# A change to a kernel

A Trainium2 kernel in raw Bass. Each change is traced through the code before it is run; then its result is given, and at the end why.

## The inputs

From the reference program:

~~~python
kernel_name = 'mk_recurrent_d2_jaxref_r8_cf61c7'
~~~

The reference program's inputs, by name, type and shape:

~~~text
L0_attn_x: float32 [1, 1024, 512]
L0_attn_Wqk_w: float32 [128, 512]
L0_attn_Wqk_b: float32 [128]
L0_attn_Wv_w: float32 [64, 512]
L0_attn_Wv_b: float32 [64]
L0_attn_Wo_w: float32 [512, 64]
L0_attn_Wo_b: float32 [512]
L0_ffn_W_base: float32 [512, 512]
L0_ffn_b_base: float32 [512]
L0_ffn_W_router: float32 [8, 512]
L0_ffn_A: float32 [8, 16, 512]
L0_ffn_B: float32 [8, 512, 16]
L1_attn_Wq: float32 [4096, 512]
L1_attn_Wk: float32 [1024, 512]
L1_attn_Wv: float32 [1024, 512]
L1_attn_Wo: float32 [512, 4096]
L1_attn_q_norm_w: float32 [128]
L1_attn_k_norm_w: float32 [128]
L1_ffn_w_up_codes: int32 [704512]
L1_ffn_w_up_absmax: float32 [11008]
L1_ffn_b_up: float32 [1376]
L1_ffn_w_up_lora_a: float32 [512, 16]
L1_ffn_w_up_lora_b: float32 [16, 1376]
L1_ffn_w_down_codes: int32 [704512]
L1_ffn_w_down_absmax: float32 [11008]
L1_ffn_b_down: float32 [512]
L1_ffn_w_down_lora_a: float32 [1376, 16]
L1_ffn_w_down_lora_b: float32 [16, 512]
~~~

## The kernel

This version passes the check below. Parts that the changes do not touch are left out, as marked.

~~~python
import math
import numpy as np
import concourse.bass as bass
from concourse import mybir
from contextlib import ExitStack
F32 = mybir.dt.float32
F32R = mybir.dt.float32r
I32 = mybir.dt.int32
ALU = mybir.AluOpType
ACT = mybir.ActivationFunctionType
AX = mybir.AxisListType
P = 128
TOK, D = 1024, 512
NT, KT = TOK // P, D // P
# ... lines 15 to 18 left out
FT = -(-FF // P)
# ... lines 20 to 60 left out
DQN = 704
# ... lines 62 to 118 left out
def slot_items(n):
# ... lines 120 to 139 left out
    head(0, "S")
    head(1, "S")
# ... lines 142 to 144 left out
    if j % 2 == 0:
        put("IV", when=s2)
        head(2, "S")
        head(1, "EX", "NR")
        keys(0)
        head(3, "S")
# ... lines 151 to 160 left out
    else:
# ... lines 162 to 164 left out
        head(2, "S")
# ... lines 166 to 170 left out
        head(3, "S")
# ... lines 172 to 236 left out
def _tables():
# ... lines 238 to 245 left out
    for n in range(STEPS):
        for x in slot_items(n):
# ... lines 248 to 256 left out
            elif x[0] == "S":
# ... lines 258 to 312 left out
def program(nc, x, w0, w1, codes, absmax, lora, consts, rows, rel, out):
    with ExitStack() as ctx:
        def sb(name, shape, dt=F32):
            return ctx.enter_context(nc.sbuf_tensor(name, shape, dt))
        def sem(name):
            return ctx.enter_context(nc.semaphore(name))
# ... lines 319 to 322 left out
        G = sb("G", [P, NT * D])
# ... lines 324 to 331 left out
        DQ = sb("DQ", [P, 4, DQN])
# ... lines 333 to 341 left out
        SLC = sb("SLC", [P, 4])
# ... lines 343 to 350 left out
        MS = sb("MS", [P, 5])
# ... lines 352 to 354 left out
        LA = DQ[:, :, :].rearrange("p a n -> p (a n)")
# ... lines 356 to 367 left out
        CODES = DQ[:, 0, :].bitcast(I32)
# ... lines 369 to 372 left out
        S = [ctx.enter_context(nc.psum_tensor(f"S{k}", [P, 1024], F32)) for k in range(2)]
        T = [ctx.enter_context(nc.psum_tensor(f"T{k}", [P, 512], F32)) for k in range(2)]
        VB = ctx.enter_context(nc.psum_tensor("VB", [P, 512], F32))
# ... lines 376 to 419 left out
        v_split = sem("v_split")
        squares0 = sem("squares0")
        k0_inv = sem("k0_inv")
        k0_ready = sem("k0_ready")
        squares = sem("squares")
        inv_ready = sem("inv_ready")
        qk_ready = sem("qk_ready")
        var_ready = sem("var_ready")
        rstd_ready = sem("rstd_ready")
        xn_ready = sem("xn_ready")
        tmp_ready = sem("tmp_ready")
        x1_ready = sem("x1_ready")
        row_ready = sem("row_ready")
        row_exp = sem("row_exp")
        y_ready = sem("y_ready")
        y_tanh = sem("y_tanh")
        gate_done = sem("gate_done")
        line = sem("line")
        line_used = sem("line_used")
        dq_selected = sem("dq_selected")
        dq_scaled = sem("dq_scaled")
        fw_high = sem("fw_high")
        fw_split = sem("fw_split")
        x2_ready = sem("x2_ready")
        pad_set = sem("pad_set")
        lora_zero = sem("lora_zero")
        stack_high = sem("stack_high")
        stack_low = sem("stack_low")
        delta_full = sem("delta_full")
        delta_added = sem("delta_added")
        d_full = sem("d_full")
        y_scaled = sem("y_scaled")
        out_done = sem("out_done")
        v_chain = sem("v_chain")
        p_chain = sem("p_chain")
        v_passed = sem("v_passed")
        p_passed = sem("p_passed")
        block = ctx.enter_context(nc.Block())
        def pb(n, a, lo, hi):
            o = a * 512 if n % 2 == 0 else 2048 + a * 1024
            return PBF[:, o + lo:o + hi]
        def kv(group, off, n):
            return R[:, KTR + off:KTR + off + n] if group % 2 == 0 else K2[:, off:off + n]
        def kvf(group, off, n):
            return kv(group, off, n).bitcast(F32)
        def w1_view(kind, k, base):
            a, n = w1_place(kind, k)
            if kind != "K":
                return r(base + a, n)
            return r(base + k * 1536, 1536).rearrange("p (k n) -> p k n", k=2)[:, :, 512:768]
        def raw_view(kind, q):
            v = RAW[:, q % 2, 0:512]
            return v.rearrange("p (k n) -> p k n", k=2) if kind == "K" else v
        def y_psum(u):
            if u in (4, 5):
# ... lines 475 to 480 stand in the diff
            return tile((FW_HI, FW_LO)[half][j])[:, kt * P:(kt + 1) * P]
        def down_weights(half, j):
            return tile((FW_HI, FW_LO)[half][j])[:, 512:1024]
        def delta_bank(j, down):
            return VB if down and j >= 2 else WB
        def r(off, n, p=P):
            return R[0:p, off:off + n]
        def rf(off, n, p=P):
            return R[0:p, off:off + n].bitcast(F32)
        @block.sync
        def _(sp):
            sp.dma_start(C[:, :], consts).then_inc(in_const, 16)
            for t in range(4):
                sp.dma_start(XS[t], x[t * P:(t + 1) * P, :]).then_inc(in_x[t], 16)
            def raw(q, src, rows_=P):
                if q >= 2:
                    sp.wait_ge(split, q - 1)
                n = src.shape[-1]
                sp.dma_start(RAW[0:rows_, q % 2, 0:n], src).then_inc(in_raw[q % 2], 16)
            for q in range(2):
                src, _, _, n = L0_CHUNKS[q]
                raw(q, w0[:, src:src + n])
            sp.dma_start(ROWS, rows).then_inc(in_rows, 16)
            for t in range(4, NT):
                sp.wait_ge(xn_ready, t - 3)
                sp.dma_start(XS[t % 4], x[t * P:(t + 1) * P, :]).then_inc(in_x[t % 4], 16)
                if t >= 5:
                    src, _, _, n = L0_CHUNKS[t - 3]
                    raw(t - 3, w0[:, src:src + n])
            for q in range(5, NL0):
                src, _, _, n = L0_CHUNKS[q]
                raw(q, w0[:, src:src + n])
            sp.dma_start(REL[:, :], rel).then_inc(out_dq, 16)
            def w1_src(kind, g, group, k):
                rows_ = w1[(2 * g + group) * P:(2 * g + group + 1) * P, :] if isinstance(g, int) \
                    else w1[bass.ds(g * (2 * P) + group * P - 1, P + 1), :][1:P + 1, :] if group \
                    else w1[bass.ds(g * (2 * P), P), :]
                if kind == "K":
                    return rows_[:, k * 1536:(k + 1) * 1536].rearrange("p (k n) -> p k n", k=2)[:, :, 512:768]
                a, n = w1_place(kind, k)
                return rows_[:, a:a + n]
            def w1_load(kind, group, k, q):
                q = QL1 + q
                sp.wait_ge(split, q - 1)
                sp.dma_start(raw_view(kind, q), w1_src(kind, 0, group, k)).then_inc(in_raw[q % 2], 16)
            def w1_first(kind, group, k):
                w1_load(kind, group, k, C_PRO[kind, group, k])
            def w1_next(kind, g, i, k):
                n = i if not isinstance(g, int) else LOOP * g + i
                q = QL1 + AT[n, ("CH", kind, k)]
                group = i // NT + {"Q": 1, "K": 1, "W": 0}[kind]
                sp.wait_ge(split, at(g, i, ("CH", kind, k)) + (QL1 - 1))
                sp.dma_start(raw_view(kind, q), w1_src(kind, g, group, k)).then_inc(in_raw[q % 2], 16)
            sp.wait_ge(pv_done, PV_BASE - 1)
            for t in range(4):
# ... lines 536 to 571 left out
            def slot(g, i):
# ... lines 573 to 615 left out
                if jj == 0 and not (isinstance(g, int) and known == 0):
                    sp.wait_ge(dq_scaled, g * 4 + (i // 4 + 1))
                    sp.dma_start(wd_dram[:, bass.ds(g * (4 * DQN) + (i // 4 - 1) * DQN, DQN)], DQ[:, 1, :])\
                        .then_inc(out_dq, 16)
                if jj == 3:
                    sp.wait_ge(dq_selected, g * 4 + i // 4 + 1)
                    sp.dma_start(DQ[:, 3, :], absmax[bass.ds(g * (4 * P) + i // 4 * P, P), :]).then_inc(in_absmax, 16)
            slots(sp, slot)
            sp.wait_ge(t_full, AT[STEPS - 1, "last"] + 1)
            for tt in range(4):
                sp.dma_start(PBF[:, (8 + tt) * D:(9 + tt) * D], x1_dram[tt * P:(tt + 1) * P, :]).then_inc(in_x1[tt], 16)
# ... lines 627 to 630 left out
            sp.dma_start(wd_dram[:, (NDQ - 1) * DQN:NDQ * DQN], DQ[:, 1, :]).then_inc(out_dq, 16)
# ... lines 632 to 641 left out
            for t in range(NT):
                tt = t % 4
                sp.wait_ge(out_done, t + 1)
                sp.dma_start(out[t * P:(t + 1) * P, :], PBF[:, (8 + tt) * D:(9 + tt) * D]).then_inc(out_y[tt], 16)
# ... lines 646 to 650 left out
            for tt in range(4):
                sp.wait_ge(out_y[tt], 32)
        @block.gpsimd
        def _(pool):
# ... lines 655 to 659 left out
            def rstd(t):
                k = t % 2
                hold(pool, var_ready, t + 1, p_passed)
                ch.link(e.tensor_scalar(VE[:, k:k + 1], MV[:, k, 1:2], 1.0, LN_EPS, ALU.mult, ALU.add))
                e.tensor_tensor(RSTD[:, k:k + 1], VE[:, k:k + 1], C[:, C_EXP:C_EXP + 1], ALU.pow).then_inc(rstd_ready, 1)
            def divide(m, a, L, count, scale):
# ... lines 666 to 668 left out
                e.tensor_scalar(pb(m, a, 0, L), pb(m, a, 0, L), RI[:, k:k + 1], scale,
                                ALU.mult, ALU.mult).then_inc(probs_ready, 1)
            def inverse_rms(g, m, count, n):
                k = m % 2
                hold(pool, squares, count, p_passed)
                ch.link(e.tensor_scalar(SQB[:, k, 0:n], SQ[:, k, 0:n], 1.0 / HD, RMS_EPS, ALU.mult, ALU.add))
                ch.link(e.tensor_tensor(SQC[:, k, 0:n], SQB[:, k, 0:n], C[:, C_EXP:C_EXP + n], ALU.pow))
                e.tensor_tensor(INV[:, k, 0:n], SQC[:, k, 0:n], C[:, bass.ds(g * 5 + C_ISL, n)], ALU.mult)\
                    .then_inc(inv_ready, 1)
            def inverse_k(b):
                hold(pool, squares0, b + 1, p_passed)
                ch.link(e.tensor_scalar(SQK[:, 1, b:b + 1], SQK[:, 0, b:b + 1], 1.0 / HD, RMS_EPS, ALU.mult, ALU.add))
# ... lines 681 to 702 left out
            ch.link(e.tensor_tensor(c1, c1, tri, ALU.mult))
            ch.link(e.tensor_tensor(CMP[:, 0, :], CMP[:, 0, :], CMP[:, 1, :], ALU.add))
            w = CMP[:, 0, :].rearrange("p (n j) -> p n j", j=NEXP)
            h4, h2 = (CMP[:, 1, 0:256].rearrange("p (n j) -> p n j", j=4), CMP[:, 1, 256:384].rearrange("p (n j) -> p n j", j=2))
            ch.link(e.tensor_tensor(h4, w[:, :, 0:4], w[:, :, 4:8], ALU.add))
            ch.link(e.tensor_tensor(h2, h4[:, :, 0:2], h4[:, :, 2:4], ALU.add))
            e.tensor_tensor(RT[:, 5, :].rearrange("p (n j) -> p n j", j=1), h2[:, :, 0:1], h2[:, :, 1:2], ALU.add)\
                .then_inc(ranked, 1)
            hold(pool, combine_ready, 1, p_passed)
            for t in range(NT):
                hn = HN[:, t * P:(t + 1) * P].rearrange("p (n r) -> p n r", r=RANK0)
                weight = RT[:, 7, t * NEXP:(t + 1) * NEXP].unsqueeze(2).to_broadcast([P, NEXP, RANK0])
                e.tensor_tensor(hn, hn, weight, ALU.mult).then_inc(hn_ready, 1)
# ... lines 716 to 725 left out
            def add_bias0(t):
                hold(pool, w_free, W_AT["F", t] + 1, p_passed)
                g = G[:, t * D:(t + 1) * D]
                e.tensor_tensor(g, g, ROWS[:, R_BB:R_BB + D], ALU.add).then_inc(y_ready, 1)
            def gate0(t):
                hold(pool, y_tanh, t + 1, p_passed)
                g = G[:, t * D:(t + 1) * D]
                ch.link(e.tensor_tensor(TMP[t % 2], TMP[t % 2], g, ALU.mult))
                e.tensor_tensor(g, g, TMP[t % 2], ALU.add).then_inc(gate_done, 1)
# ... lines 735 to 749 left out
            for t in range(NT + 1):
                if t < NT:
                    hold(pool, tmp_ready, t + 1, p_passed)
                    hold(pool, in_x[t % 4], 16 * (t // 4 + 3), p_passed)
                    e.tensor_tensor(XS[t % 4], XS[t % 4], TMP[t % 4], ALU.add).then_inc(x1_ready, 1)
# ... lines 755 to 807 left out
            def add_x1(u):
                tt = u % 4
                pool.wait_ge(y_scaled, u + 1)
                hold(pool, in_x1[tt], 16 * (u // 4 + 1), p_passed)
                xx = PBF[:, (8 + tt) * D:(9 + tt) * D]
                e.tensor_tensor(xx, xx, G[:, u * D:(u + 1) * D], ALU.add).then_inc(out_done, 1)
# ... lines 814 to 818 left out
        def _(act):
# ... lines 820 to 832 left out
            def qk_halves(i, blk, bank, done):
                if i >= 2:
                    act.wait_ge(t_free, T_A[("QK",) + (QK_FIRST + QK_THEN)[i - 2]] + 1)
                e.activation(TMP[2 + i % 2], bank[:, :], ACT.Identity, bias=BQ[:, blk:blk + 1],
                             scale=MS[:, 2:3] if blk < 2 else MS[:, 4:5]).then_inc(qk_part, 1)
# ... lines 838 to 857 left out
            def exp0(x, p):
# ... lines 859 to 861 left out
                e.activation(PT0[x % 2][:, p * 1024:(p + 1) * 1024], S[p][:, :], ACT.Exp).then_inc(st_exp, 1)
# ... lines 863 to 868 left out
            def tanh0(t):
                act.wait_ge(y_ready, t + 1)
                if t >= 2:
                    act.wait_ge(gate_done, t - 1)
                e.activation(TMP[t % 2], G[:, t * D:(t + 1) * D], ACT.Tanh, scale=0.5).then_inc(y_tanh, 1)
# ... lines 874 to 878 left out
            for x in range(NBX):
                for it in unit_items(x):
# ... lines 881 to 884 left out
                    elif it[0] == "HN":
                        t = it[1]
                        act.wait_ge(w_full, W_AT["F", t] + 1)
                        e.activation(G[:, t * D:(t + 1) * D], WB[:, :], ACT.Copy).then_inc(w_free, 1)
# ... lines 889 to 928 left out
            def high_q(m, tq, bq):
                act.wait_ge(t_full, tq)
                e.activation(r(QT + m % 2 * 1024, 512), bq[:, :], ACT.Copy, scale=QKW[:, 0:1]).then_inc(t_act, 1)
            def high_k(group, b, tk, bk):
                act.wait_ge(t_full, tk)
                e.activation(kv(group, b * P, P), bk[:, 0:P], ACT.Copy, scale=QKW[:, 1:2]).then_inc(t_act, 1)
            def exp1(m, a, L, count):
                act.wait_ge(s_free, count)
                k = m % 2 * 4 + a
                e.activation(pb(m, a, 0, L), pb(m, a, 0, L), ACT.Exp, scale=-1.0, bias=NM[:, k:k + 1],
# ... lines 939 to 962 left out
            def lines(g, i, part):
                jj = i % 4
                todo = {(1, 0): (0, 1), (1, 1): (2,), (2, 0): (3, 4), (2, 1): (5,), (3, 0): (6,), (3, 1): (7,)}
                for ln in todo.get((jj, part), ()):
# ... lines 967 to 976 left out
                    e.activation(DQ[:, to, :], CODES, ACT.Copy, scale=sc, bias=bi).then_inc(line, 1)
            def slot(g, i):
# ... lines 979 to 981 left out
                for it in slot_items(known):
# ... lines 983 to 988 left out
                                     ACT.Copy).then_inc(t_act, 1)
                    elif it[0] == "EX":
                        exp1(i + 1, it[1], L, at(g, i, ("S", it[1])) + (1 - S_PRO))
                    elif it == "PQ":
                        sum_squares(i + 2, at(g, i, "PQ") + 1, None)
                    elif it == "WO":
                        act.wait_ge(t_act, at(g, i, "WO"))
                        act.sem_inc(t_act, 1)
                    elif it == "PKV":
                        squares_k(i + 2, at(g, i, "PKV") + 1, T[AT[known, "PKV"] % 2])
                    elif it == "QK":
                        high_q(i + 2, at(g, i, "QT") + 1, T[AT[known, "QT"] % 2])
                        if (known, "KT") in AT:
                            high_k(i // NT + 1, i % NT, at(g, i, "KT") + 1, T[AT[known, "KT"] % 2])
                    elif it == "E":
                        act.wait_ge(pv_done, at(g, i, ("PV", block_of(i))) + 1)
                        e.activation(r(OT + i % 2 * 1024, 512), VB[:, :], ACT.Copy).then_inc(ot_high, 1)
                    elif it[0] == "CH":
                        kind, c = it[1], it[2]
                        if c == 0 and kind == "Q":
                            act.wait_ge(t_full, at(g, i, "PKV") + 1)
                        elif c == 0 and kind == "K":
                            act.wait_ge(t_full, at(g, i - 1, "PKV") + 1)
                        elif c == 0:
                            act.wait_ge(t_full, at(g, i - 1, "WO") + 1)
                        act.wait_ge(in_raw[(QL1 + AT[known, it]) % 2], raw_count(g, i, it))
                        e.activation(w1_view(kind, c, W_H), raw_view(kind, QL1 + AT[known, it]), ACT.Copy).then_inc(w_high, 1)
                    elif it[0] == "FA":
                        x = it[1]
                        act.wait_ge(t_full, AT[known, it] + 1)
                        dst, n = (AU, 512) if x == 0 else (AD + (x - 1) * 512, min(512, FT * P - (x - 1) * 512))
                        e.activation(r(dst, n, STACK), T[AT[known, it] % 2][0:STACK, 0:n], ACT.Copy).then_inc(t_act, 1)
                    elif it == "FB":
                        act.wait_ge(in_lora, 16 * 12)
                        e.activation(r(BU, FT * P, STACK), RAWF[0:STACK, 0:FT * P], ACT.Copy).then_inc(stack_high, 1)
                        e.activation(r(BD, D, STACK), VSF[0:STACK, :], ACT.Copy).then_inc(stack_high, 1)
                    elif it[0] == "FH":
                        high_tile(it[1])
                    elif it == "UP":
                        relu(0)
                    elif it == "DA":
                        lines(g, i, 0)
                    elif it == "DB":
                        lines(g, i, 1)
            def high_tile(j):
                act.wait_ge(delta_added, 2 * max(j, FT - 1 if j == FT - 2 else 0) + 2)
                e.activation(tile(FW_HI[j]), STAGE[j % 4], ACT.Copy).then_inc(fw_high, 1)
            def relu(u):
                k, j = up_at(u), u % FT
                act.wait_ge(t_full, k + 1)
                if u >= 2:
                    act.wait_ge(t_free, up_at(u - 2) + 1)
                if u == FT - 1:
                    act.wait_ge(pad_set, 1)
                e.activation(PBF[:, 2048 + u % 2 * 512:2560 + u % 2 * 512], T[k % 2][:, :], ACT.Relu,
                             bias=C[:, C_BUP + j:C_BUP + j + 1]).then_inc(t_act, 1)
# ... lines 1045 to 1052 stand in the diff
            act.sem_inc(t_act, 1)
            high_tile(2)
            for u in range(2 * FT):
                for j in DELTA_AT.get(u, ()):
                    high_tile(j)
                if u == FT - 1:
                    for tt in range(4):
                        tanh1(tt)
                if u + 2 < 2 * FT:
                    relu(u + 2)
            for tt in range(4, NT):
                tanh1(tt)
        @block.vector
        def _(dve):
            e = nc.vector
            ch = Tally(dve, v_chain, v_passed)
            def stats(t, src):
                k = t % 2
                ch.link(e.bn_stats(ST[:, k, :], src))
                e.bn_aggr(MV[:, k, :], ST[:, k, :]).then_inc(var_ready, 1)
            def apply(t, src, slot_):
                k = t % 2
                dve.wait_ge(var_ready, t + 1)
                dve.wait_ge(rstd_ready, t + 1)
                e.tensor_scalar(XN[slot_], src, MV[:, k, 0:1], RSTD[:, k:k + 1], ALU.subtract, ALU.mult)\
                    .then_inc(xn_ready, 1)
            def low_xt(k, t):
                dve.wait_ge(t_act, k + 1)
                e.tensor_tensor(XT[:, 1, :, t * P:(t + 1) * P], T[k % 2][:, :].rearrange("p (k n) -> p k n", k=KT),
                                XT[:, 0, :, t * P:(t + 1) * P].bitcast(F32), ALU.subtract).then_inc(t_free, 1)
            dve.wait_ge(in_const, 16)
            ch.done(e.tensor_scalar(QKW[:, 0:1], C[:, C_QKW:C_QKW + 1], 1.0 / math.sqrt(HD), None, ALU.mult))
            e.memset(CMP[:, 0, 0:8], 0.0).then_inc(dq_scaled, 1)
            ch.done(e.tensor_copy(QKW[:, 1:2], C[:, C_QKW + 1:C_QKW + 2]))
            ch.done(e.tensor_scalar(SLC[:, :], C[:, C_SLOPE:C_SLOPE + 4], -1.0, None, ALU.mult))
            lq, lk = C[:, C_MASK + 1:C_MASK + 2], C[:, C_MASK + 3:C_MASK + 4]
            ch.link(e.tensor_tensor(MS[:, 0:1], lq, lk, ALU.mult))
            ch.done(e.tensor_tensor(MS[:, 1:2], C[:, C_MASK:C_MASK + 1], MS[:, 0:1], ALU.add))
            ch.done(e.tensor_tensor(MS[:, 2:3], lq, MS[:, 0:1], ALU.subtract))
            ch.done(e.tensor_tensor(MS[:, 3:4], C[:, C_MASK + 2:C_MASK + 3], MS[:, 0:1], ALU.add))
            e.tensor_tensor(MS[:, 4:5], lk, MS[:, 0:1], ALU.subtract).then_inc(masks_ready, 1)
            ch.settle()
            dve.wait_ge(masks_ready, 1)
            for blk in range(4):
                b = C[:, C_BQK + blk:C_BQK + blk + 1]
                if blk < 2:
                    e.tensor_tensor(BQ[:, blk:blk + 1], b, MS[:, 2:3], ALU.mult).then_inc(masks_ready, 1)
                else:
                    e.scalar_tensor_tensor(BQ[:, blk:blk + 1], b, MS[:, 4:5], MS[:, 0:1], ALU.mult, ALU.add)\
                        .then_inc(masks_ready, 1)
            ch.done(e.memset(SHF, 0.0))
            for t in range(NT + 2):
                if t < NT:
                    dve.wait_ge(in_x[t % 4], 16 * (t // 4 + 1))
                    if t >= 2:
                        dve.wait_ge(xn_ready, t - 1)
# ... lines 1109 to 1115 left out
            def join_parts(i, blk, nt, done):
# ... lines 1117 to 1119 left out
                e.scalar_tensor_tensor(r(dst, 512), rf(PT + i % 2 * 512, 512), high, TMP[2 + i % 2], ALU.mult, ALU.add)\
# ... lines 1121 to 1124 left out
            def var(t):
# ... lines 1126 to 1128 left out
                e.tensor_tensor(VF[:, t, :, 0:E0], T[k % 2][:, 0:64].rearrange("p (h e) -> p h e", h=H0),
                                ROWS[:, R_BV:R_BV + 64].rearrange("p (h e) -> p h e", h=H0), ALU.add)\
                    .then_inc(t_free, 1)
            def max0(x):
                dve.wait_ge(s_full, x + 1)
                e.tensor_reduce(MX[:, x:x + 1], S[x % 2][:, :], AX.X, ALU.max, negate=True).then_inc(max_done, 1)
# ... lines 1135 to 1155 left out
            ch.done(e.tensor_reduce(RT[:, 3, 8:16], by_e(2), AX.X, ALU.add))
# ... lines 1157 to 1161 left out
            ch.done(e.tensor_tensor(by_e(4), by_e(2), over_e(RT[:, 3, 16:24]), ALU.mult))
# ... lines 1163 to 1197 left out
            def add_shift(u):
# ... lines 1199 to 1201 left out
                e.tensor_tensor(r(q, 512), T[k % 2][:, :], rf(q, 512), ALU.add).then_inc(m_free, 1)
# ... lines 1203 to 1206 left out
            def route():
                dve.wait_ge(ranked, 1)
                ch.link(e.scalar_tensor_tensor(RT[:, 6, :], RT[:, 5, :], 1.5, RT[:, 4, :], ALU.is_lt, ALU.mult))
                ch.link(e.tensor_reduce(RT[:, 3, 24:32], by_e(6), AX.X, ALU.add))
                ch.link(e.reciprocal(RT[:, 3, 32:40], RT[:, 3, 24:32]))
                ch.link(e.tensor_tensor(by_e(7), by_e(6), over_e(RT[:, 3, 32:40]), ALU.mult))
                e.tensor_scalar(RT[:, 7, :], RT[:, 7, :], 2.0, None, ALU.mult).then_inc(combine_ready, 1)
# ... lines 1214 to 1231 left out
            for s in range(OUT_STEPS):
                if s < NT:
# ... lines 1234 to 1242 left out
                    e.scalar_tensor_tensor(on[:, :, 0, :], sums[:, :, 0:E0], -1.0 / math.sqrt(H0 * E0), inv,
                                           ALU.mult, ALU.mult).then_inc(on_ready, 1)
                    e.scalar_tensor_tensor(on[:, :, 1, :], sums[:, :, 0:E0], -1.0 / math.sqrt(H0 * E0), inv,
                                           ALU.mult, ALU.mult).then_inc(t_free, 1)
                if 1 <= s <= NT:
# ... lines 1248 to 1253 left out
                    e.scalar_tensor_tensor(r(o + P, P), rf(o, P), C[:, C_MASK + 3:C_MASK + 4], T[k % 2][:, 0:P],
                                           ALU.mult, ALU.subtract).then_inc(t_free, 1)
                if 2 <= s <= NT + 1:
# ... lines 1257 to 1262 left out
                    e.tensor_tensor(tmp, WB[:, :], ROWS[:, R_BO:R_BO + D], ALU.add).then_inc(w_free, 1)
                    dve.wait_ge(w_free, W_OUT + t + 1)
                    e.scalar_tensor_tensor(tmp, tmp, 0.5, G[:, t * D:(t + 1) * D], ALU.mult, ALU.mult)\
# ... lines 1266 to 1285 left out
            def scale_qk(m, icount, tcopy):
                dve.wait_ge(inv_ready, icount)
                k = m % 2
                q = e.tensor_tensor(QN[:, 0:4 * HD].rearrange("p (a n) -> p a n", a=4),
                                    WB[:, :].rearrange("p (a n) -> p a n", a=4),
                                    INV[:, k, 0:4].unsqueeze(2).to_broadcast([P, 4, HD]), ALU.mult)
                q.then_inc(w_free, 1)
                if tcopy is not None:
                    dve.wait_ge(t_free, tcopy)
                    e.tensor_scalar(QN[:, 4 * HD:5 * HD], QN[:, 4 * HD:5 * HD], INV[:, k, 4:5], None, ALU.mult)\
                        .then_inc(qk_ready, 1)
            def low_q(m, tq, bq):
                o = QT + m % 2 * 1024
                dve.wait_ge(t_act, tq)
                e.scalar_tensor_tensor(r(o + 512, 512), bq[:, :], QKW[:, 0:1], rf(o, 512), ALU.mult, ALU.subtract)\
                    .then_inc(t_free, 1)
            def low_k(group, b, tk, bk):
                dve.wait_ge(t_act, tk)
                e.scalar_tensor_tensor(kv(group, TOK + b * P, P), bk[:, 0:P], QKW[:, 1:2], kvf(group, b * P, P),
                                       ALU.mult, ALU.subtract).then_inc(t_free, 1)
            def bias_max(m, a, L, scount, bank):
                hold(dve, s_full, scount, v_passed)
                k = m % 2 * 4 + a
                e.tensor_tensor_reduce(out=pb(m, a, 0, L), in0=bank[:, 0:L], in1=REL[:, TOK - L:TOK],
                                       scale=SLC[:, a:a + 1], scalar=3.0e38, op0=ALU.add, op1=ALU.min,
# ... lines 1311 to 1315 left out
            def clear_output(k):
                ch.done(e.memset(G[:, k * 1024:(k + 1) * 1024], 0.0))
# ... lines 1318 to 1326 left out
            def scale0(b):
                dve.wait_ge(k0_inv, b + 1)
                ch.settle()
                e.tensor_scalar(KN[b % 2], KN[b % 2], SQK[:, 2, b:b + 1], None, ALU.mult).then_inc(k0_ready, 1)
# ... lines 1331 to 1354 left out
            for a in range(4):
                bias_max(0, a, P, S_PRO + a + 1, S[a % 2])
            def combine(g, i, part):
                jj = i % 4
                chunk = g * 4 + i // 4
                if jj == 0 and part == 0 and not (isinstance(g, int) and LOOP * g + i == 0):
                    dve.wait_ge(in_absmax, chunk * 16)
                    e.tensor_tensor(DQ[:, 1, :], DQ[:, 1, :], DQ[:, 3, :], ALU.mult).then_inc(dq_scaled, 1)
                todo = {(1, 0): (1,), (1, 1): (2,), (2, 0): (3,), (2, 1): (5,), (3, 0): (6,), (3, 1): (7,)}
                for ln in todo.get((jj, part), ()):
# ... lines 1365 to 1368 left out
                    e.tensor_tensor(DQ[:, b, :], DQ[:, b, :], DQ[:, 3, :], op).then_inc(line_used, 1)
                if (jj, part) == (3, 1):
                    ch.link(e.tensor_scalar(CODES, CODES, 8, None, ALU.bitwise_and))
                    hold(dve, line_used, chunk * 6 + 6, v_passed)
                    e.copy_predicated(DQ[:, 1, :], CODES, DQ[:, 2, :]).then_inc(dq_selected, 1)
                    dve.wait_ge(dq_selected, chunk + 1)
            def slot(g, i):
# ... lines 1376 to 1378 left out
                for it in slot_items(known):
                    if it[0] == "S":
                        a = it[1]
                        if i % NT == NT - 1 and a == 0:
                            ch.link(e.tensor_scalar(SLC[:, :], C[:, bass.ds(g * 8 + (C_SLOPE + (i // NT + 1) * 4), 4)],
                                                    -1.0, None, ALU.mult))
# ... lines 1385 to 1387 left out
                        bias_max(i + 1, a, L, at(g, i, it) + 1, S[AT[known, it] % 2])
                    elif it[0] == "T":
                        low_pt(at(g, i, it) + 1, None, T[AT[known, it] % 2], AT[i, ("PV", it[1])])
                    elif it == "WO":
# ... lines 1392 to 1394 left out
                        e.tensor_tensor(G[:, t * D:(t + 1) * D], G[:, t * D:(t + 1) * D],
                                        T[AT[known, "WO"] % 2][:, :], ALU.add).then_inc(t_free, 1)
# ... lines 1397 to 1407 left out
                    elif it == "QK":
                        low_q(i + 2, at(g, i, "QT") + 1, T[AT[known, "QT"] % 2])
                        if (known, "KT") in AT:
                            low_k(i // NT + 1, i % NT, at(g, i, "KT") + 1, T[AT[known, "KT"] % 2])
                    elif it == "E":
                        o = OT + i % 2 * 1024
                        dve.wait_ge(ot_high, n0 + 1 + OT_BASE)
                        e.tensor_tensor(r(o + 512, 512), VB[:, :], rf(o, 512), ALU.subtract).then_inc(ot_low, 1)
                    elif it[0] == "CH":
                        kind, c = it[1], it[2]
                        dve.wait_ge(w_high, at(g, i, it) + (QL1 + 1))
                        e.tensor_tensor(w1_view(kind, c, W_L), raw_view(kind, QL1 + AT[known, it]),
                                        w1_view(kind, c, W_H).bitcast(F32), ALU.subtract).then_inc(split, 1)
                    elif it[0] == "FA":
                        x, k = it[1], AT[known, it]
                        dst, n = (AU, 512) if x == 0 else (AD + (x - 1) * 512, min(512, FT * P - (x - 1) * 512))
                        dve.wait_ge(t_act, k + 1)
                        e.tensor_tensor(R[64:STACK, dst:dst + n], T[k % 2][64:STACK, 0:n],
                                        R[64:STACK, dst:dst + n].bitcast(F32), ALU.subtract).then_inc(t_free, 1)
                    elif it == "FB":
                        dve.wait_ge(stack_high, 2)
                        e.tensor_tensor(R[32:64, BU:BU + FT * P], RAWF[32:64, 0:FT * P],
                                        R[32:64, BU:BU + FT * P].bitcast(F32), ALU.subtract).then_inc(stack_low, 1)
                        e.tensor_tensor(R[32:64, BD:BD + D], VSF[32:64, :], R[32:64, BD:BD + D].bitcast(F32),
                                        ALU.subtract).then_inc(stack_low, 1)
                    elif it[0] == "FU":
                        add_delta(it[1], 0)
                    elif it[0] == "FV":
                        add_delta(it[1], 1)
                    elif it == "UP":
                        split_up(0)
                    elif it == "DA":
                        combine(g, i, 0)
                    elif it == "DB":
                        combine(g, i, 1)
            def add_delta(j, down):
                dve.wait_ge(delta_full, 2 * j + down + 1)
                dve.wait_ge(in_fw[j % 4], 16 * (j // 4 + 1))
                half = STAGE[j % 4][:, down * 512:down * 512 + 512]
                e.tensor_tensor(half, half, delta_bank(j, down)[:, :], ALU.add).then_inc(delta_added, 1)
            def split_up(u):
                k, o = up_at(u), X2 + u % 2 * 1024
                src = PBF[:, 2048 + u % 2 * 512:2560 + u % 2 * 512]
                dve.wait_ge(t_act, k + 1)
                if u - 2 == FT - 1:
                    dve.wait_ge(d_full, 4)
                elif u >= 2:
                    dve.wait_ge(x2_ready, down_count(u - 2))
                ch.link(e.tensor_copy(r(o, 512), src))
                e.tensor_tensor(r(o + 512, 512), src, rf(o, 512), ALU.subtract).then_inc(t_free, 1)
            def gate1(u):
                dve.wait_ge(y_tanh, NT + u + 1)
                y = DQ[:, u % 4, 0:D]
                e.scalar_tensor_tensor(y, y, 1.0, y_psum(u), ALU.add, ALU.mult).then_inc(y_ready, 1)
            def result(u):
# ... lines 1463 to 1468 stand in the diff
            add_delta(2, 1)
            dve.wait_ge(t_full, T_LAST + 1)
            dve.wait_ge(t_free, T_LAST)
            e.tensor_tensor(G[:, 4 * D:5 * D], G[:, 4 * D:5 * D], T[T_LAST % 2][:, :], ALU.add).then_inc(t_free, 1)
            for u in range(2 * FT):
                for j in DELTA_AT.get(u, ()):
                    add_delta(j, 0)
                    add_delta(j, 1)
                if u == 0:
                    dve.wait_ge(in_absmax, NDQ * 16)
                    e.tensor_tensor(DQ[:, 1, :], DQ[:, 1, :], DQ[:, 3, :], ALU.mult).then_inc(dq_scaled, 1)
                if u == FT - 1:
                    for tt in range(4):
                        gate1(tt)
                if u + 2 < 2 * FT:
                    split_up(u + 2)
                if u in (FT - 1, FT):
# ... lines 1486 to 1493 stand in the diff
            def mm3(dst, lh, ll, rh, rl, start, stop):
                e.matmul(dst, lh, rh, start=start, stop=False)
                e.matmul(dst, lh, rl, start=False, stop=False)
                return e.matmul(dst, ll, rh, start=False, stop=stop)
            def xt(half, kt, a, n):
                return XT[:, half, kt, a:a + n]
            def ring(k):
                if isinstance(k, int) and k < 2:
                    return
                pe.wait_ge(t_free, k - 1)
            def transpose_x(k, t, count):
                ring(k)
                pe.wait_ge(xn_ready, count)
                for kt in range(KT):
                    last = e.transpose(T[k % 2][:, kt * P:(kt + 1) * P], XN[t % 4][:, kt * P:(kt + 1) * P], IDENT)
                last.then_inc(t_full, 1)
            pe.wait_ge(in_const, 16)
            for t in range(NT):
                transpose_x(T_LN0 + t, t, t + 1)
            def qk(blk, nt):
                k = T_A["QK", blk, nt]
                ring(k)
                for kt in range(KT):
                    c = kt * 512 + blk * P
                    last = mm3(T[k % 2][:, :], r(WQK_H + c, P), r(WQK_L + c, P), xt(0, kt, nt * 512, 512),
                               xt(1, kt, nt * 512, 512), kt == 0, kt == KT - 1)
                last.then_inc(t_full, 1)
            def var(t):
                k = T_A["VAR", t]
                ring(k)
                for kt in range(KT):
                    c = kt * NVAR
                    last = mm3(T[k % 2][:, 0:NVAR], xt(0, kt, t * P, P), xt(1, kt, t * P, P), r(WVAR_H + c, NVAR),
                               r(WVAR_L + c, NVAR), kt == 0, kt == KT - 1)
                last.then_inc(t_full, 1)
            def rows0(u, h):
                b = h * 32
                return slice(b, b + 32), u % 2 * 1024, u // 2 * 512
            def max0(x):
                qb, h = x // HEADS, x % HEADS
                if x >= 2:
                    pe.wait_ge(max_done, x - 1)
                b = slice(h * 32, h * 32 + 32)
                for c in range(2):
                    last = e.matmul(S[x % 2][:, c * 512:(c + 1) * 512], R[b, QS + qb * P:QS + (qb + 1) * P],
                                    R[b, KS + c * 512:KS + (c + 1) * 512], start=True, stop=True)
                last.then_inc(s_full, 1)
            def base(t, kt):
                if kt == 0 and t:
                    pe.wait_ge(w_free, W_AT["F", t])
                c = kt * 512
                mm3(WB[:, :], xt(0, kt, t * P, P), xt(1, kt, t * P, P), r(WBASE_H + c, D), r(WBASE_L + c, D), kt == 0, False)
            pe.wait_ge(split, W0_QK)
            pe.wait_ge(t_free, NT)
            qk(*QK_FIRST[0])
# ... lines 1549 to 1609 left out
            def keys0(x, p):
# ... lines 1611 to 1617 left out
                for h in (2 * p, 2 * p + 1):
                    b, blk, tok = rows0(u, h)
                    kc, qc = KS + blk + kb * P, QS + blk + tok
                    last = e.matmul(S[p][:, h % 2 * 512:(h % 2 + 1) * 512], R[b, kc:kc + P], R[b, qc:qc + 512],
# ... lines 1622 to 1744 left out
            for a in range(4):
                if a < 2:
                    pe.wait_ge(st_exp, 2 * NBX)
                scores1(0, a, P, a - 1 if a >= 2 else None, T_BASE, S[a % 2])
# ... lines 1749 to 1769 left out
            def slot(g, i):
# ... lines 1771 to 1773 left out
                for it in slot_items(known):
                    if it[0] == "S":
# ... lines 1776 to 1781 left out
                        scores1(i + 1, it[1], L, u - (1 + S_PRO), prev, S[AT[known, it] % 2])
# ... lines 1783 to 1799 left out
                        project_q(block_of(i + 2), at(g, i, "PQ"), lambda kt: at(g, loaded, ("CH", "Q", kt)))
                    elif it == "PKV":
                        project_kv(i % NT, at(g, i, "PKV"), T[AT[known, "PKV"] % 2], at(g, i // NT * NT, ("CH", "K", 1)))
                    elif it == "QK":
                        pe.wait_ge(qk_ready, g * LOOP + i + 3)
                        transpose_q(at(g, i, "QT"), T[AT[known, "QT"] % 2])
                        if block_of(i):
                            values1(g, i, block_of(i) - 1)
                        if (known, "KT") in AT:
                            transpose_k(at(g, i, "KT"), T[AT[known, "KT"] % 2], QN[:, 4 * HD:5 * HD])
                    elif it[0] == "FA":
                        x, k = it[1], at(g, i, it)
                        ring(k)
                        if x == 0:
                            pe.wait_ge(in_lora, 16 * 9)
                        first, n = (0, KT) if x == 0 else (KT + (x - 1) * 4, min(4, FT - (x - 1) * 4))
                        for a in range(n):
                            last = e.transpose(T[k % 2][0:STACK, a * P:(a + 1) * P],
                                               RAWF[:, (first + a) * STACK:(first + a + 1) * STACK], IDENT)
                        last.then_inc(t_full, 1)
                    elif it[0] == "FU":
                        delta_up(it[1])
                    elif it[0] == "FV":
                        delta_down(it[1])
                    elif it == "UP":
                        values1(g, i, block_of(i) - 1)
                        up(0)
                    elif it == "E":
                        if known == STEPS - 2:
                            values1(g, i, block_of(i) - 1)
                        values1(g, i, block_of(i))
            def delta_up(j):
                if j == 0:
                    pe.wait_ge(w_free, W_END)
                    pe.wait_ge(stack_low, 2)
                    pe.wait_ge(t_free, AT[STEPS - 4, ("FA", 3)] + 1)
                else:
                    pe.wait_ge(delta_added, 2 * j - (0 if j <= 2 else 1))
                for kt in range(KT):
                    last = e.matmul(WB[:, kt * P:(kt + 1) * P], r(AU + kt * P, P, STACK), r(BU + j * P, P, STACK),
                                    start=True, stop=True)
                last.then_inc(delta_full, 1)
            def delta_down(j):
                if j == 2:
                    pe.wait_ge(ot_low, STEPS + OT_BASE)
                else:
                    pe.wait_ge(delta_added, 2 * j + 1 if j < 2 else 2 * j)
                e.matmul(delta_bank(j, 1)[:, :], r(AD + j * P, P, STACK), r(BD, D, STACK), start=True, stop=True)\
                    .then_inc(delta_full, 1)
            def up(u):
                k, tg, j = up_at(u), u // FT, u % FT
                if tg == 0:
                    pe.wait_ge(fw_split, j + 1)
                ring(k)
                for kt in range(KT):
# ... lines 1855 to 1866 stand in the diff
                        if tt == 2:
                            pe.wait_ge(y_ready, NT + 2)
                    last = mm3(y_psum(tg * 4 + tt), r(o + tt * P, P), r(o + 512 + tt * P, P), down_weights(0, j),
# ... lines 1870 to 1876 stand in the diff
            up(1)
            delta_down(2)
            output1(0, STEPS, STEPS + OT_BASE, T_LAST, T[T_LAST % 2])
            for u in range(2 * FT):
# ... lines 1881 to 1889 stand in the diff
    a = {k: np.asarray(v) for k, v in inputs.items()}
    def tiles(w):
        k = w.shape[0] // P
        return w.reshape(k, P, -1).transpose(1, 0, 2).reshape(P, -1)
    qk = a["L0_attn_Wqk_w"].reshape(H0, E0, 2, D)
    bqk = a["L0_attn_Wqk_b"].reshape(H0, E0, 2)
    stacked, bias = [], []
    for w in range(2):
        q = np.broadcast_to(qk[:, None, :, w, :], (H0, 4, E0, D)).reshape(2 * P, D)
        stacked.append(q)
        bias.append(np.broadcast_to(bqk[:, None, :, w], (H0, 4, E0)).reshape(2, P))
    w_qk = np.concatenate(stacked).T
    w_var = np.concatenate([a["L0_attn_Wv_w"], a["L0_ffn_A"].reshape(NEXP * RANK0, D), a["L0_ffn_W_router"]])
    w_var = np.pad(w_var, ((0, NVAR - len(w_var)), (0, 0))).T
    w_exp = a["L0_ffn_B"].transpose(0, 2, 1).reshape(P, D)
    w_o = np.broadcast_to(a["L0_attn_Wo_w"].T.reshape(H0, 1, E0, D), (H0, 2, E0, D)).reshape(P, D)
    w0 = np.concatenate([tiles(w_qk), tiles(w_var), tiles(a["L0_ffn_W_base"].T), w_exp, w_o], 1)
    wq = a["L1_attn_Wq"].reshape(HKV, GRP * HD, D)
    wk = a["L1_attn_Wk"].reshape(HKV, HD, D)
    wv = a["L1_attn_Wv"].reshape(HKV, HD, D)
    wo = a["L1_attn_Wo"].T.reshape(HKV, GRP * HD, D)
    w1 = np.concatenate([np.concatenate([tiles(np.concatenate([wq[g], wk[g], wv[g]]).T), tiles(wo[g])], 1)
                         for g in range(HKV)])
    pad = FT * P - FF
    def ff_layout(up, down):
        up = np.pad(up.reshape(FF, D), ((0, pad), (0, 0))).reshape(FT, P, KT, P).transpose(3, 0, 2, 1)
        down = np.pad(down.reshape(D, FF), ((0, 0), (0, pad))).reshape(D, FT, P).transpose(2, 1, 0)
        both = np.concatenate([up.reshape(P, FT, D), down], 2).reshape(P, NDQ, DQN)
        return both.transpose(1, 0, 2).reshape(NDQ * P, DQN)
    codes = ff_layout(a["L1_ffn_w_up_codes"], a["L1_ffn_w_down_codes"])
    absmax = ff_layout(np.repeat(a["L1_ffn_w_up_absmax"], 64), np.repeat(a["L1_ffn_w_down_absmax"], 64))
    def wide(w):
        return np.pad(w, ((0, 0), (0, P - w.shape[1])))
    def tall(w):
        return np.pad(w, ((0, P - w.shape[0]), (0, 0)))
    lora = np.concatenate([
        tiles(wide(a["L1_ffn_w_up_lora_a"])), tall(np.pad(a["L1_ffn_w_up_lora_b"], ((0, 0), (0, pad)))),
        tiles(wide(np.pad(a["L1_ffn_w_down_lora_a"], ((0, pad), (0, 0))))),
        tall(np.concatenate([a["L1_ffn_w_down_lora_b"], a["L1_ffn_b_down"][None, :]]))], 1)
    p = np.arange(P)
    e = np.arange(NEXP)
    tri = np.broadcast_to((e[None, :] < e[:, None]).reshape(1, -1), (P, NEXP * NEXP))
    copy = p % 32 // E0
    low_q, low_k = copy >= 2, copy % 2 == 1
    masks = np.stack([1 - 2 * low_q, low_q, 1 - 2 * low_k, low_k], 1)
    heads = HKV * GRP
    start = 2 ** (-2 ** (-(math.log2(heads) - 3)))
    slopes = np.array([start * start ** i for i in range(heads)], np.float32)
    inverse = np.concatenate([(1.0 / slopes.astype(np.float64)).reshape(HKV, GRP), np.ones((HKV, 1))], 1)
    consts = np.concatenate([
        np.eye(P), tri, masks, np.stack([*bias[0], *bias[1]], 1),
        np.stack([a["L1_attn_q_norm_w"], a["L1_attn_k_norm_w"]], 1),
        np.pad(a["L1_ffn_b_up"], (0, pad)).reshape(FT, P).T,
        np.broadcast_to(slopes, (P, heads)), np.broadcast_to(inverse.reshape(1, -1), (P, HKV * 5)),
        np.broadcast_to([-0.5] * 5 + [-1.0] * 4, (P, 9)),
# ... lines 1945 to 1957 left out
~~~

## The check

Each version is built for the chip and then run in the instruction-level simulator with its race detector on. The run must end, and the outputs must be finite and agree with the reference within bounds. A version can fail by a data race, a semaphore race, a deadlock, NaN or inf, wrong values, a read of memory that it has not written, or a refusal by the build. The simulator fills memory that was never written with NaN and refuses most reads of bytes that still belong to an earlier tile. The race detector takes semaphore waits and drains, with what follows from them, as order. Queue order serves between TensorE's matmuls and transposes, except in the row-tile case below; on another engine it does not order a compute instruction's write after an earlier compute instruction's read, whatever the distance. It also counts as data races, when nothing orders them, two engines on one PSUM bank and 32-partition quadrant, reads included; two matmuls from different row tiles of one tiling mode into one bank and quadrant; and two Pool instructions in which different Q7 cores both read or both write the same 16 partitions, the cores being counted from each operand's start partition. A wait on an engine's compute instruction covers its earlier compute instructions. Most reads of SBUF or PSUM bytes last written under another tensor's name are refused, padding included.

## Change 1, to the kernel above

~~~diff
--- before.py
+++ after.py
@@ -475,6 +475,10 @@
                 return (VB, WB)[u - 4][:, :]
             a = u % 4 if u < 4 else u - 6
             return S[a // 2][:, a % 2 * D:(a % 2 + 1) * D]
+        def tanh_out(u):
+            if u < 4:
+                return DQ[:, u, 0:D]
+            return S[1][:, u % 2 * D:(u % 2 + 1) * D] if u < 6 else T[u % 2][:, :]
         def tile(block):
             return R[:, block * 1024:(block + 1) * 1024] if block < 21 else K2[:, (block - 21) * 1024:(block - 20) * 1024]
         def up_weights(half, j, kt):
@@ -1045,8 +1049,8 @@
             def tanh1(u):
                 act.wait_ge(d_full, u + 1)
                 if u >= 4:
-                    act.wait_ge(y_scaled, u - 3)
-                e.activation(DQ[:, u % 4, 0:D], y_psum(u), ACT.Tanh, scale=0.5).then_inc(y_tanh, 1)
+                    act.wait_ge(y_ready, NT + 4)
+                e.activation(tanh_out(u), y_psum(u), ACT.Tanh, scale=0.5).then_inc(y_tanh, 1)
             slots(act, slot)
             relu(1)
             act.wait_ge(t_act, T_LAST)
@@ -1463,6 +1467,15 @@
                 dve.wait_ge(y_ready, NT + u + 1)
                 g = G[:, u * D:(u + 1) * D]
                 e.scalar_tensor_tensor(g, DQ[:, u % 4, 0:D], 0.5, g, ALU.mult, ALU.mult).then_inc(y_scaled, 1)
+            def weigh(u):
+                dve.wait_ge(y_tanh, NT + u + 1)
+                dve.wait_ge(y_scaled, u - 3)
+                e.scalar_tensor_tensor(DQ[:, u % 4, 0:D], y_psum(u), 0.5, G[:, u * D:(u + 1) * D], ALU.mult, ALU.mult)\
+                    .then_inc(y_ready, 1)
+            def gated(u):
+                dve.wait_ge(y_ready, NT + u + 1)
+                e.scalar_tensor_tensor(G[:, u * D:(u + 1) * D], tanh_out(u), 1.0, DQ[:, u % 4, 0:D], ALU.add, ALU.mult)\
+                    .then_inc(y_scaled, 1)
             slots(dve, slot)
             add_delta(2, 0)
             split_up(1)
@@ -1486,8 +1499,8 @@
                     for tt in (0, 1) if u == FT - 1 else (2, 3):
                         result(tt)
             for u in range(4, 8):
-                gate1(u)
-                result(u)
+                weigh(u)
+                gated(u)
         @block.tensor
         def _(pe):
             e = nc.tensor
@@ -1855,12 +1868,12 @@
                     last = mm3(T[k % 2][:, :], up_weights(0, j, kt), up_weights(1, j, kt), xt(0, kt, tg * 512, 512),
                                xt(1, kt, tg * 512, 512), kt == 0, kt == KT - 1)
                 last.then_inc(t_full, 1)
-            def down(u):
+            def down(u, tiles=range(4)):
                 tg, j, o = u // FT, u % FT, X2 + u % 2 * 1024
                 pe.wait_ge(t_free, up_at(u) + 1)
                 if u == 0:
                     pe.wait_ge(s_free, S_END - S_PRO)
-                for tt in range(4):
+                for tt in tiles:
                     if tg and j == 0:
                         if tt == 0:
                             pe.wait_ge(delta_added, 2 * FT)
@@ -1870,7 +1883,7 @@
                                down_weights(1, j), j == 0, j == FT - 1)
                     if j == FT - 1:
                         last.then_inc(d_full, 1)
-                if j < FT - 1:
+                if j < FT - 1 and u < 2 * FT - 2:
                     last.then_inc(x2_ready, 1)
             slots(pe, slot)
             delta_up(2)
@@ -1881,9 +1894,14 @@
                 for j in DELTA_AT.get(u, ()):
                     delta_up(j)
                     delta_down(j)
-                down(u)
+                if u < 2 * FT - 2:
+                    down(u)
                 if u + 2 < 2 * FT:
                     up(u + 2)
+            down(2 * FT - 2, (0, 1, 2))
+            down(2 * FT - 1, (0, 1, 2))
+            down(2 * FT - 2, (3,))
+            down(2 * FT - 1, (3,))
 def kernel(**inputs):
     import concourse.bacc as bacc
     from concourse.bass_utils import run_bass_kernel_spmd
~~~

### Trace

1. The hunks, in order.
 - `tanh_out(u)`: new helper. u<4 gives `DQ[:, u, 0:D]`; u=4,5 gives the halves of `S[1]`; u=6,7 gives `T[0]`, `T[1]`.
 - `tanh1`: for u>=4 the wait `y_scaled >= u-3` becomes `y_ready >= NT+4`, and the output becomes `tanh_out(u)`.
 - `weigh`, `gated`: new VectorE functions on `y_tanh`, `y_scaled`, `y_ready`, `DQ`, `G`, y banks and tanh banks.
 - Vector tail: `gate1`/`result` for u=4..7 become `weigh`/`gated`.
 - `down(u, tiles=range(4))`: loops over the given tiles; `x2_ready` is no longer raised for u >= 2*FT-2.
 - TensorE tail: the last two `down` calls split into tiles 0..2 of both, then tile 3 of both.

2. Map of PSUM. `y_psum`: u=0,1 are the halves of `S[0]`; u=2,3 the halves of `S[1]`; u=4 is `VB`, u=5 is `WB`; u=6,7 use a=u-6, the halves of `S[0]` again. Each half is 512 fp32 = 2 KiB, one bank. So for u=4..7 tanh reads VB, WB, S[0]a, S[0]b and writes S[1]a, S[1]b, T[0], T[1]. No instruction reads and writes one bank.

3. Operand legality. ScalarE reads PSUM and writes fp32 PSUM, which the Trainium skill's PSUM page permits for 4-byte dtypes. `weigh` takes `y_psum(u)` from PSUM and `G` from SBUF; `gated` takes `tanh_out(u)` from PSUM and `DQ` from SBUF. That keeps to the one PSUM tensor input per VectorE instruction that the page allows. Widths are all 512.

4. Can the tanh write into `S[1]` for u=4,5 overtake old readers? `S[1]` was read by ACT in tanh1(2), tanh1(3) and by VectorE in gate1(2), gate1(3). `y_ready` stands at 8 after `add_bias0`; gate1(0..3) lift it to 9..12. The wait is for NT+4=12, raised by gate1(3), which itself waited `y_tanh >= NT+4`. That covers both engines' reads, and TensorE's writes through `d_full`. During the second token group TensorE writes only VB, WB and S[0], so `S[1]` is free.

5. Can tanh(6) or tanh(7) write `T[k]` before the last relu has finished reading it? ACT queue order would not serve for a write after a read. The wait is `d_full >= 7`. That increment is on `down(2*FT-1, (0,1,2))`, tile 2, and `down` begins with `pe.wait_ge(t_free, up_at(u) + 1)`. That count comes from `split_up(2*FT-1)`, which held `dve.wait_ge(t_act, k + 1)`, raised by relu's completion. The chain orders both final relus before the write. `split_up` reads PBF, not T, and no `up` follows 2*FT-1. Earlier T readers, such as the `T_LAST` add into G, lie under lower `t_free` counts. Ordered.

6. `d_full` counting with split tiles. The first group's `down(FT-1)` brings 4. Then `down(2*FT-1, (0,1,2))` gives 5,6,7 and `down(2*FT-1, (3,))` gives 8. These match u+1 for u=4..7. `down(2*FT-2, ...)` has j=FT-2, so it raises no `d_full`.

7. Does the reordering harm accumulation? `start` is j==0 only, so neither late call starts a group. Tiles 0..2 finish in VB, WB, S[0]a; tile 3 gets its FT-2 term, then its FT-1 term, in S[0]b. Each tile has its own bank, so no clearing of bits crosses tiles. The operands are `X2` and `X2+1024`: u=2*FT-2 is even and u=2*FT-1 odd. Both halves stay resident, since the last `split_up` is for 2*FT-1. The weight tiles have no printed later writer.

8. Removed `x2_ready` increment: who needs it? `split_up(u)` waits for `down_count(u-2)`, and the largest u-2 is 2*FT-3. That value is raised by `down(2*FT-3)`, still called in the loop with `u < 2*FT-2`. `down_count` itself is in left-out lines; no printed wait reaches for the dropped count.

9. Concurrency of banks at the tail. While TensorE finishes tile 3 in S[0]b, ACT may do tanh(6): reads S[0]a, writes T[0]. VectorE `weigh(4)` reads VB after `y_tanh >= 13`, so after tanh(4) stopped reading VB. `gated(4)` reads S[1]a while ACT may write S[1]b. `weigh(6)` reads S[0]a after tanh(6); TensorE is at most in S[0]b. `gated(6)` reads T[0] while ACT may write T[1]. Every simultaneous pair is in different banks. tanh(7) waits for `d_full >= 8`, so it does not meet TensorE in S[0]b.

10. DQ reuse. Formerly ACT waited `y_scaled`; now DQ slot u%4 is rewritten by `weigh(u)`. Its old users: tanh1 write, gate1 in place, and `result(u-4)` as reader. `weigh` holds `dve.wait_ge(y_scaled, u - 3)`: u=4 needs 1, raised by result(0); u=7 needs 4, raised by result(3). The wait that left ACT reappears on the new writer.

11. G. `weigh(u)` reads G and `gated(u)` overwrites it. `gated` waits `y_ready >= NT+u+1`, i.e. 13 for u=4, raised by `weigh(4)` itself, so read precedes write. The same wait makes the DQ product visible. The earlier `T_LAST` write to `G[:, 4*D:5*D]` is complete by then: `y_scaled >= 1` comes from a later VectorE instruction, and a wait covers earlier ones. Pool's `add_x1(u)` needs `y_scaled >= u+1`; results give 1..4, gated gives 5..8.

12. Semaphore hygiene. `y_ready` after 8 comes only from VectorE, in queue order: gate1 to 12, weigh to 16. TensorE's wait for `NT + 2` is still met by gate1(1). ACT's wait for 12 cannot be met by a weigh: `weigh(4)` comes after gate1(3) and needs tanh(4). After 8, no two engines feed `y_ready`.

13. Could the tail lock? tanh(4) needs gate1(3), which VectorE issues at u=FT-1, before all `split_up` calls of the last pairs. `weigh(4)` needs tanh(4), which needs `d_full` 5, which needs `split_up(2*FT-1)`, issued at loop trip 2*FT-3. ACT issues relu(2*FT-1) in that same trip, before tanh1(4). No TensorE wait in the tail depends on weigh or gated, so no cycle forms.

14. Values. Before: ((tanh+1)·y)·0.5·g. After: (tanh+1)·(0.5·y·g). Same product, with rounding differences only.

15. Lines 627-641 of the SP tail are not all printed, so a wait there cannot be traced; the totals of `y_scaled`, `y_ready` and `d_full` are unchanged. The riskiest new access is the ACT write into `T[u % 2]`, closed by `d_full` through `pe.wait_ge(t_free, up_at(u) + 1)`. No fault was found; the forecast is that the version passes.

Verdict before the run: it passes the check (chance of passing: 89 in 100).

### Result

The version passed the check. It also gave the right result on a Trainium2 chip.

## Why change 1 passed

A near version failed with a data race:

~~~text
PsumBankConflict: PSUM bank conflict (core 0): DVE READ(VB) and the earlier Activation READ(VB) both use PSUM bank 6, partitions 0-31, and nothing orders them: the earlier instruction is Activation instruction #1523 and engine DVE is only synchronized with Activation instructions through #1522.
Prior Instruction I-5759 : ACT Activation wait:S[y_ready]>=12 out=[dt.float32@S1_set:[[1024, 128], [1, 512]]] in=[dt.float32@VB_set:[[512, 128], [1, 512]], 0, 0.5, 0] func=ActivationFunctionType.Tanh  update:S[y_tanh]++1
[cut]
~~~

From that version to this one:

~~~diff
--- before.py
+++ after.py
@@ -1469,10 +1469,9 @@
                 e.scalar_tensor_tensor(g, DQ[:, u % 4, 0:D], 0.5, g, ALU.mult, ALU.mult).then_inc(y_scaled, 1)
             def weigh(u):
-                dve.wait_ge(d_full, u + 1)
+                dve.wait_ge(y_tanh, NT + u + 1)
                 dve.wait_ge(y_scaled, u - 3)
                 e.scalar_tensor_tensor(DQ[:, u % 4, 0:D], y_psum(u), 0.5, G[:, u * D:(u + 1) * D], ALU.mult, ALU.mult)\
                     .then_inc(y_ready, 1)
             def gated(u):
-                dve.wait_ge(y_tanh, NT + u + 1)
                 dve.wait_ge(y_ready, NT + u + 1)
                 e.scalar_tensor_tensor(G[:, u * D:(u + 1) * D], tanh_out(u), 1.0, DQ[:, u % 4, 0:D], ALU.add, ALU.mult)\
~~~

The easiest place to break is `VB` at u=4. `tanh1(4)` reads it on ScalarE and `weigh(4)` reads it on VectorE, and both need `d_full` to reach 5. In the near version `weigh` waited with `dve.wait_ge(d_full, u + 1)`, which orders it after TensorE but not after the tanh. The message reports exactly that: a DVE read of VB against Activation #1523, a Tanh with output in S1, with DVE synchronized only through #1522. The DVE instruction is cut from the message, but is likely `weigh(4)`.

Here `weigh` has `dve.wait_ge(y_tanh, NT + u + 1)`, which is 13 for u=4 and is raised by `tanh1(4)` on completion. The same wait, ahead of `gated(u)` on VectorE, also covers the tanh output that `gated` reads; it therefore needs only `y_ready`.

The deciding rule comes from the message and the PSUM page alike: two engines on one bank and quadrant collide, read against read included. The page reports this on trn2 for a ScalarE read with a VectorE read. The near version on a chip: not run.

Another new risk, tanh overwriting `T[u % 2]`, is closed by `d_full`: the `down(2*FT-1, ...)` calls that raise it to 7 and 8 wait on `t_free` from `split_up(2*FT-1)`, which waited on relu's `t_act`.

The trace in hindsight. Step 9 decided it: `weigh(4)` reads VB after `y_tanh` reaches 13, so after `tanh1(4)` stopped reading. The near version's message confirms that this wait is needed.

Step 4 is false in "During the second token group TensorE writes only VB, WB and S[0]": `up(u)` also writes `T[k % 2]` in that group. The step's result that `S[1]` is free still holds, since `y_psum` for u=4..7 never names `S[1]`.

Step 8 left the body of `down_count` unseen, and step 15 left the unprinted SP tail open. The pass shows no fault from either in the simulator, and the chip run gave the right result.

To carry over. When a change lets a second engine read a PSUM bank and quadrant that another engine also reads, check that the other reader's completion follows from what it waited for; a wait on the bank's producer alone, where the producer did not wait for the other reader, leaves read against read unordered.
